# Start-up PSUM bank assignment for the Q/K projections, and the split of the first batch's pick evacuations between ScalarE and VectorE

A Trainium2 kernel in raw Bass, reviewed for correctness before it was run.

## The reference

~~~python
import numpy as np
import jax
import jax.numpy as jnp
def _softmax(x, axis=-1):
    return jax.nn.softmax(x, axis=axis)
def _gelu(x):
    return jax.nn.gelu(x, approximate=True)
def _silu(x):
    return jax.nn.silu(x)
def _sigmoid(x):
    return jax.nn.sigmoid(x)
def _layernorm(x, axis=-1, eps=1e-05):
    m = jnp.mean(x, axis=axis, keepdims=True)
    v = jnp.var(x, axis=axis, keepdims=True)
    return (x - m) / jnp.sqrt(v + eps)
def _scatter_add(tgt, idx, src, axis=0):
    return tgt.at[idx].add(src)
def _segment_sum(src, seg, n):
    return jax.ops.segment_sum(src, seg, n)
kernel_name = 'mk_decoder_preln_d1_seqx_r8_6c8fbd'
def setup_inputs(seed: int=0):
    np.random.seed(seed)
    _w = jnp.asarray
    def _rec_inputs():
        import jax
        import jax.numpy as jnp
        _rk = jax.random.key(seed)
        x = -0.0001033 + 0.9999 * jax.random.normal(jax.random.fold_in(_rk, 1), (2, 512, 128), jnp.float32)
        _lenS = 512 - jax.random.randint(jax.random.fold_in(_rk, 7), (2,), 0, max(1, 512 // 4) + 1, jnp.int32)
        _lenS2 = 32 - jax.random.randint(jax.random.fold_in(_rk, 8), (2,), 0, max(1, 32 // 4) + 1, jnp.int32)
        _ctx_1024P = jax.random.normal(jax.random.fold_in(_rk, 11), (2, 16, 128), jnp.float32)
        _ctx_1024c = jax.random.dirichlet(jax.random.fold_in(_rk, 511), 0.3 * jnp.ones((16,), jnp.float32), (2, 32))
        _ctx_1024t = jnp.einsum('bsk,bkd->bsd', _ctx_1024c, _ctx_1024P)
        _ctx_1024t = _ctx_1024t * jax.lax.rsqrt(jnp.mean(jnp.square(_ctx_1024t)) + 1e-12) * 0.953939
        ctx_1024 = -0.000292821 + 1.00034 * (_ctx_1024t + 0.3 * jax.random.normal(jax.random.fold_in(_rk, 611), (2, 32, 128), jnp.float32))
        return (x, ctx_1024)
    x, ctx_1024 = _rec_inputs()
    def _L0_attn_setup():
        import jax, jax.numpy as jnp
        import numpy as np
        B, S, D, H, R = (2, 256, 128, 16, 64)
        HD = D // H
        VOCAB = 2 * R + 1
        key = jax.random.key(seed)
        ks = jax.random.split(key, 7)
        s = 0.02
        return {'x': jax.random.normal(ks[0], (B, S, D), jnp.float32), 'W_qkv': jax.random.normal(ks[1], (D, 3 * D), jnp.float32) * s, 'b_qkv': jnp.zeros((3 * D,), jnp.float32), 'W_out': jax.random.normal(ks[2], (D, D), jnp.float32) * s, 'b_out': jnp.zeros((D,), jnp.float32), 'rel_emb_k': jax.random.normal(ks[3], (VOCAB, HD), jnp.float32) * s, 'rel_emb_v': jax.random.normal(ks[4], (VOCAB, HD), jnp.float32) * s}
    _L0_attn_all = _L0_attn_setup()
    _L0_attn_in = {k: v for k, v in _L0_attn_all.items() if k in ('W_qkv', 'b_qkv', 'W_out', 'b_out', 'rel_emb_k', 'rel_emb_v')}
    del _L0_attn_all
    def _L0_xattn_setup():
        import jax, jax.numpy as jnp
        import numpy as np
        from jax import lax
        B, T, F = (32, 128, 128)
        CONV_UNITS = 256
        SHORT_UNITS = 256
        RATE = 4
        key = jax.random.key(seed)
        k1, k2, k3 = jax.random.split(key, 3)
        inputs = jax.random.normal(k1, (B, T, F), dtype=jnp.float32)
        memory = jax.random.normal(k2, (B, CONV_UNITS + SHORT_UNITS, F), dtype=jnp.float32)
        conv_w = jax.random.normal(k3, (RATE, F, F), dtype=jnp.float32) * 0.02
        conv_b = jnp.zeros((F,), dtype=jnp.float32)
        return {'inputs': inputs, 'memory': memory, 'conv_w': conv_w, 'conv_b': conv_b, 'conv_units': CONV_UNITS, 'short_units': SHORT_UNITS, 'rate': RATE}
    _L0_xattn_all = _L0_xattn_setup()
    _L0_xattn_in = {k: v for k, v in _L0_xattn_all.items() if k in ('conv_w', 'conv_b')}
    del _L0_xattn_all
    def _L0_ffn_setup():
        import jax, jax.numpy as jnp
        import numpy as np
        D = 128
        H = 16
        DH = D // H
        DC = D // 4
        HID = 256
        G = 2
        EPG = 4
        E = G * EPG
        TOPK = 2
        EPS = 1e-06
        B, T = (2, 256)
        def _rope_sincos(t, dh):
            inv_freq = 1.0 / 10000.0 ** (jnp.arange(0, dh, 2, dtype=jnp.float32) / dh)
            ang = jnp.arange(t, dtype=jnp.float32)[:, None] * inv_freq[None, :]
            return (jnp.sin(ang), jnp.cos(ang))
        def _apply_rope(x, sin, cos):
            x1 = x[..., ::2]
            x2 = x[..., 1::2]
            r = jnp.stack([x1 * cos - x2 * sin, x1 * sin + x2 * cos], axis=-1)
            return r.reshape(x.shape)
        def _swiglu(x):
            a, b = jnp.split(x, 2, axis=-1)
            return jax.nn.silu(a) * b
        def _rmsnorm(x, w):
            return x * jax.lax.rsqrt(jnp.mean(x * x, axis=-1, keepdims=True) + EPS) * w
        key = jax.random.key(seed)
        ks = jax.random.split(key, 14)
        s = 0.02
        return {'src': jax.random.normal(ks[0], (B, T, D), jnp.float32), 'Wq': jax.random.normal(ks[1], (D, D), jnp.float32) * s, 'Wk_c': jax.random.normal(ks[2], (D, DC), jnp.float32) * s, 'Wv_c': jax.random.normal(ks[3], (D, DC), jnp.float32) * s, 'Wk': jax.random.normal(ks[4], (DC, D), jnp.float32) * s, 'Wv': jax.random.normal(ks[5], (DC, D), jnp.float32) * s, 'Wo': jax.random.normal(ks[6], (D, D), jnp.float32) * s, 'W_shared_in': jax.random.normal(ks[7], (D, 2 * HID), jnp.float32) * s, 'W_shared_out': jax.random.normal(ks[8], (HID, D), jnp.float32) * s, 'W1_shared': jax.random.normal(ks[9], (D, 2 * HID), jnp.float32) * s, 'W2_experts': jax.random.normal(ks[10], (E, HID, D), jnp.float32) * s, 'Wg_gate': jax.random.normal(ks[11], (D, G), jnp.float32) * s, 'We_gate': jax.random.normal(ks[12], (D, E), jnp.float32) * s, 'group_bias': jnp.zeros((G,), jnp.float32), 'expert_bias': jnp.zeros((E,), jnp.float32), 'norm1_w': jnp.ones((D,), jnp.float32), 'norm2_w': jnp.ones((D,), jnp.float32)}
    _L0_ffn_all = _L0_ffn_setup()
    _L0_ffn_in = {k: v for k, v in _L0_ffn_all.items() if k in ('Wq', 'Wk_c', 'Wv_c', 'Wk', 'Wv', 'Wo', 'W_shared_in', 'W_shared_out', 'W1_shared', 'W2_experts', 'Wg_gate', 'We_gate', 'group_bias', 'expert_bias', 'norm1_w', 'norm2_w')}
    del _L0_ffn_all
    return {'x': x, 'ctx_1024': ctx_1024, 'L0_attn_W_qkv': _L0_attn_in['W_qkv'], 'L0_attn_b_qkv': _L0_attn_in['b_qkv'], 'L0_attn_W_out': _L0_attn_in['W_out'], 'L0_attn_b_out': _L0_attn_in['b_out'], 'L0_attn_rel_emb_k': _L0_attn_in['rel_emb_k'], 'L0_attn_rel_emb_v': _L0_attn_in['rel_emb_v'], 'L0_xattn_conv_w': _L0_xattn_in['conv_w'], 'L0_xattn_conv_b': _L0_xattn_in['conv_b'], 'L0_ffn_Wq': _L0_ffn_in['Wq'], 'L0_ffn_Wk_c': _L0_ffn_in['Wk_c'], 'L0_ffn_Wv_c': _L0_ffn_in['Wv_c'], 'L0_ffn_Wk': _L0_ffn_in['Wk'], 'L0_ffn_Wv': _L0_ffn_in['Wv'], 'L0_ffn_Wo': _L0_ffn_in['Wo'], 'L0_ffn_W_shared_in': _L0_ffn_in['W_shared_in'], 'L0_ffn_W_shared_out': _L0_ffn_in['W_shared_out'], 'L0_ffn_W1_shared': _L0_ffn_in['W1_shared'], 'L0_ffn_W2_experts': _L0_ffn_in['W2_experts'], 'L0_ffn_Wg_gate': _L0_ffn_in['Wg_gate'], 'L0_ffn_We_gate': _L0_ffn_in['We_gate'], 'L0_ffn_group_bias': _L0_ffn_in['group_bias'], 'L0_ffn_expert_bias': _L0_ffn_in['expert_bias'], 'L0_ffn_norm1_w': _L0_ffn_in['norm1_w'], 'L0_ffn_norm2_w': _L0_ffn_in['norm2_w']}
def reference(x, ctx_1024, L0_attn_W_qkv, L0_attn_b_qkv, L0_attn_W_out, L0_attn_b_out, L0_attn_rel_emb_k, L0_attn_rel_emb_v, L0_xattn_conv_w, L0_xattn_conv_b, L0_ffn_Wq, L0_ffn_Wk_c, L0_ffn_Wv_c, L0_ffn_Wk, L0_ffn_Wv, L0_ffn_Wo, L0_ffn_W_shared_in, L0_ffn_W_shared_out, L0_ffn_W1_shared, L0_ffn_W2_experts, L0_ffn_Wg_gate, L0_ffn_We_gate, L0_ffn_group_bias, L0_ffn_expert_bias, L0_ffn_norm1_w, L0_ffn_norm2_w):
    import jax
    import jax.numpy as jnp
    def _L0_attn_ref(x, W_qkv, b_qkv, W_out, b_out, rel_emb_k, rel_emb_v):
        import jax, jax.numpy as jnp
        import numpy as np
        B, S, D, H, R = (2, 256, 128, 16, 64)
        HD = D // H
        VOCAB = 2 * R + 1
        b, s, d = x.shape
        hd = d // H
        idx = jnp.arange(s)
        dist = jnp.clip(idx[None, :] - idx[:, None], -R, R) + R
        pe_k = rel_emb_k[dist]
        pe_v = rel_emb_v[dist]
        qkv = (x @ W_qkv + b_qkv).reshape(b, s, 3, H, hd)
        qkv = jnp.transpose(qkv, (2, 0, 3, 1, 4))
        q, k, v = (qkv[0], qkv[1], qkv[2])
        q = q / jnp.sqrt(jnp.asarray(hd, x.dtype))
        score = jnp.einsum('bhqd,bhkd->bhqk', q, k) + jnp.einsum('bhqd,qkd->bhqk', q, pe_k)
        attn = jax.nn.softmax(score, axis=-1)
        ctx = jnp.einsum('bhqk,bhkd->bhqd', attn, v) + jnp.einsum('bhqk,qkd->bhqd', attn, pe_v)
        ctx = jnp.transpose(ctx, (0, 2, 1, 3)).reshape(b, s, d)
        return ctx @ W_out + b_out
    def _L0_xattn_ref(inputs, memory, conv_w, conv_b, conv_units, short_units, rate):
        import jax, jax.numpy as jnp
        import numpy as np
        from jax import lax
        B, T, F = (32, 128, 128)
        CONV_UNITS = 256
        SHORT_UNITS = 256
        RATE = 4
        b, t, f = inputs.shape
        conv_mem = memory[:, :conv_units]
        short_mem = memory[:, -short_units:]
        old_memory = short_mem[:, :t]
        compression = lax.conv_general_dilated(old_memory, conv_w, window_strides=(rate,), padding='VALID', dimension_numbers=('NWC', 'WIO', 'NWC')) + conv_b
        tc = compression.shape[1]
        new_short = jnp.concatenate([short_mem[:, t:], inputs], axis=1)
        new_conv = jnp.concatenate([conv_mem[:, tc:], compression], axis=1)
        return jnp.concatenate([new_conv, new_short], axis=1)
    def _L0_ffn_ref(src, Wq, Wk_c, Wv_c, Wk, Wv, Wo, W_shared_in, W_shared_out, W1_shared, W2_experts, Wg_gate, We_gate, group_bias, expert_bias, norm1_w, norm2_w):
        import jax, jax.numpy as jnp
        import numpy as np
        D = 128
        H = 16
        DH = D // H
        DC = D // 4
        HID = 256
        G = 2
        EPG = 4
        E = G * EPG
        TOPK = 2
        EPS = 1e-06
        B, T = (2, 256)
        def _rope_sincos(t, dh):
            inv_freq = 1.0 / 10000.0 ** (jnp.arange(0, dh, 2, dtype=jnp.float32) / dh)
            ang = jnp.arange(t, dtype=jnp.float32)[:, None] * inv_freq[None, :]
            return (jnp.sin(ang), jnp.cos(ang))
        def _apply_rope(x, sin, cos):
            x1 = x[..., ::2]
            x2 = x[..., 1::2]
            r = jnp.stack([x1 * cos - x2 * sin, x1 * sin + x2 * cos], axis=-1)
            return r.reshape(x.shape)
        def _swiglu(x):
            a, b = jnp.split(x, 2, axis=-1)
            return jax.nn.silu(a) * b
        def _rmsnorm(x, w):
            return x * jax.lax.rsqrt(jnp.mean(x * x, axis=-1, keepdims=True) + EPS) * w
        Bb, Tt, C = src.shape
        q = (src @ Wq).reshape(Bb, Tt, H, DH).transpose(0, 2, 1, 3)
        k = (src @ Wk_c @ Wk).reshape(Bb, Tt, H, DH).transpose(0, 2, 1, 3)
        v = (src @ Wv_c @ Wv).reshape(Bb, Tt, H, DH).transpose(0, 2, 1, 3)
        sin, cos = _rope_sincos(Tt, DH)
        q = _apply_rope(q, sin, cos)
        k = _apply_rope(k, sin, cos)
        attn = jnp.einsum('bhqd,bhkd->bhqk', q, k) / np.sqrt(DH).astype(np.float32)
        attn = jax.nn.softmax(attn, axis=-1)
        sa = jnp.einsum('bhqk,bhkd->bhqd', attn, v)
        sa = sa.transpose(0, 2, 1, 3).reshape(Bb, Tt, C) @ Wo
        x = _rmsnorm(src + sa, norm1_w)
        S = Bb * Tt
        flat = x.reshape(S, C)
        shared = _swiglu(flat @ W_shared_in) @ W_shared_out
        g_probs = jax.nn.softmax(flat @ Wg_gate + group_bias, -1)
        g_idx = jnp.argmax(g_probs, axis=-1)
        e_logits = flat @ We_gate + expert_bias
        e_group = jnp.arange(E) // EPG
        in_group = e_group[None, :] == g_idx[:, None]
        e_probs = jax.nn.softmax(jnp.where(in_group, e_logits, -jnp.inf), -1)
        g_prob = jnp.take_along_axis(g_probs, g_idx[:, None], axis=1)
        p_expert = e_probs * g_prob
        topv, topi = jax.lax.top_k(p_expert, TOPK)
        w = jnp.zeros((S, E), flat.dtype).at[jnp.arange(S)[:, None], topi].set(topv)
        h = _swiglu(flat @ W1_shared)
        routed = jnp.zeros_like(shared)
        for e in range(E):
            routed = routed + h @ W2_experts[e] * w[:, e:e + 1]
        out = x + (shared + routed).reshape(Bb, Tt, C)
        return _rmsnorm(out, norm2_w)
    x = x + _L0_attn_ref(_layernorm(x, axis=-1), L0_attn_W_qkv, L0_attn_b_qkv, L0_attn_W_out, L0_attn_b_out, L0_attn_rel_emb_k, L0_attn_rel_emb_v)
    x = x + _L0_xattn_ref(ctx_1024, _layernorm(x, axis=-1), L0_xattn_conv_w, L0_xattn_conv_b, 256, 256, 4)
    x = x + _L0_ffn_ref(_layernorm(x, axis=-1), L0_ffn_Wq, L0_ffn_Wk_c, L0_ffn_Wv_c, L0_ffn_Wk, L0_ffn_Wv, L0_ffn_Wo, L0_ffn_W_shared_in, L0_ffn_W_shared_out, L0_ffn_W1_shared, L0_ffn_W2_experts, L0_ffn_Wg_gate, L0_ffn_We_gate, L0_ffn_group_bias, L0_ffn_expert_bias, L0_ffn_norm1_w, L0_ffn_norm2_w)
    return x
_drawn_inputs = setup_inputs
def setup_inputs(seed=0):
    import zlib
    import numpy as np
    out = dict(_drawn_inputs(seed))
    spreads = {'L0_attn_b_qkv': (0.0, 0.1),
     'L0_attn_b_out': (0.0, 0.1),
     'L0_xattn_conv_b': (0.0, 0.781),
     'L0_ffn_group_bias': (0.0, 0.8),
     'L0_ffn_expert_bias': (0.0, 0.8),
     'L0_ffn_norm1_w': (1.0, 0.2),
     'L0_ffn_norm2_w': (1.0, 0.2)}
    factors = {'L0_attn_W_qkv': 8.0,
     'L0_attn_rel_emb_k': 8.0,
     'L0_attn_rel_emb_v': 8.0,
     'L0_ffn_Wq': 8.0,
     'L0_ffn_Wk_c': 8.0,
     'L0_ffn_Wv_c': 8.0,
     'L0_ffn_Wk': 8.0,
     'L0_ffn_Wv': 8.0,
     'L0_ffn_Wo': 8.0,
     'L0_ffn_W_shared_in': 8.0,
     'L0_ffn_W_shared_out': 8.0,
     'L0_ffn_W1_shared': 8.0,
     'L0_ffn_W2_experts': 8.0,
     'L0_ffn_Wg_gate': 8.0,
     'L0_ffn_We_gate': 8.0}
    for name, (base, spread) in spreads.items():
        noise = np.random.default_rng([zlib.crc32(name.encode()), seed]).standard_normal(out[name].shape)
        drawn = base * np.exp(spread * noise) if base else spread * noise
        out[name] = jnp.asarray(drawn.astype(out[name].dtype))
    for name, factor in factors.items():
        out[name] = (out[name] * factor).astype(out[name].dtype)
    return out
~~~

## The kernel before

This version passed the check below.

Parts that the change does not touch are left out, as marked.

~~~python
from contextlib import ExitStack
import concourse.bass as bass
from concourse import mybir
F32 = mybir.dt.float32
BF16 = mybir.dt.bfloat16
ALU = mybir.AluOpType
ACT = mybir.ActivationFunctionType
AX_X = mybir.AxisListType.X
P = 128
B, S, D, H = 2, 512, 128, 16
HD = D // H
NT = B * S // P
IT = S // P
TOK = B * S
R = 64
SLOTS = 6
KR = HD * SLOTS
KM = KR + 2
KF = KM + 3 * IT
Q_PARTS = (0, 1, 2, 0, 0, 1)
K_PARTS = (0, 0, 0, 1, 2, 1)
EXT = 512
ZERO = 255
VW = HD + 1
VROW = 2 * HD + IT
SLOTS_P = 16
FIRST_W = 64
RELS = 2 * R + 1
DC, HID, NE, NG = 32, 256, 8, 2
EPG = NE // NG
LN_EPS, RMS_EPS = 1e-5, 1e-6
Q_SCALE = float(HD) ** -0.5
XW = P // IT
PAIRS = H // 2
CTX, RATE = 32, 4
CONV = CTX // RATE
C_BQ, C_BK, C_ONE_REL, C_ONE_QK = range(4)
R_BV, R_LO, R_HI, R_BOUT, R_CONV, R_N1, R_N2 = range(7)
GROUP = 12
QK_BANKS = ((2, 3), (7, 6))
V_BANKS = (1, 7)
PAIR_BANKS = (slice(2, 4), slice(0, 2))
SCORES_AT = (15, 16, 18, 19, 21, 22, 24, 25)
BIAS_AT = (8, 11, 14, 17)
PV_AT = (22, 24, 26, 28)
CREL_AT = (29, 30, 31, 32)
PICK_ORDER = ((0, 2), (1, 3), (4, 6), (5, 7))
PAIR_ORDER = (0, 2, 1, 3, 4, 6, 5, 7)
MID_AT = (76, 124)
AGAIN_AT = (105, 115, 125, 134, 150, 158, 166, 174)
FRONT_AT = (161.5, 201.5)
LAST = 193.6
TURNS = ((0, 0), (0, 1), (1, 0), (0, 2), (1, 1), (0, 3), (1, 2), (1, 3))
def side(u):
    return -1 if u % IT < IT // 2 else 1
def second(u):
    return (1 if side(u) < 0 else 0), IT - 1
def regions(u, jt):
    lo, hi = (jt, jt + 1) if side(u) < 0 else (jt - 1, jt)
    parts = [(max(lo, 0), min(hi, IT - 1), 0), (0, lo - 1, 2), (hi + 1, IT - 1, 1)]
    return [(a, z - a + 1, c) for a, z, c in parts if z >= a]
def relative_plan():
    plan = [(-1, 0, "relk", 0, 0)]
    for n, k in enumerate((0, 1, 2)):
        plan.append((-1, 1 + n, "pick", 0, k))
    for k, t in ((3, 0), (4, 1), (5, 2), (6, 3), (7, 4)):
        plan.append((t, 3, "pick", 0, k))
    for k, t in enumerate((6, 9, 12, 13, 17, 23, 29, 34)):
        plan.append((t, 3, "pick", 1, k))
    plan += [(5, 9, "far_ones", 0, 0), (35, 9, "far_ones", 1, 0), (14, 4, "v1", 0, 0), (16, 3.5, "zero", 0, 0)]
    for u in range(NT):
# ... lines 72 to 123 left out
def build(nc, t):
    with ExitStack() as ctx:
        def sb(name, shape, dt=F32):
            return ctx.enter_context(nc.sbuf_tensor(name, shape, dt))
# ... lines 128 to 189 left out
        cos, sin = spare[:, 0:S], spare[:, S:2 * S]
        w_q, w_o = spare[:, 1024:1152], spare[:, 1152:1280]
        w_kc, w_vc = spare[:, 1280:1312], spare[:, 1312:1344]
        w_k, w_v = spare[0:DC, 1344:1472], spare[0:DC, 1472:1600]
        w_gate, b_gate = spare[:, 1600:1610], spare[:, 1610:1620]
        tri = spare[:, 1620:1636]
        w_qs, w_ks = spare[:, 1636:1764], spare[0:DC, 1764:1892]
        w_conv = spare[:, 1892:2404].rearrange("p (r o) -> p r o", r=RATE)
        hid = [[a[:, 1024 * w:1024 * w + 1024].rearrange("p (k t) -> p k t", k=2) for w in range(2)] for a in (rel_v[:, 0:2048], part_sb[:, 0:2048])]
        staged = part_sb[:, 2048:3072].rearrange("p (t d) -> p t d", d=D)
        gsc = [eb[:, 3328 + 512 * b:3840 + 512 * b] for b in range(B)]
        silu = eb[:, 4352:5376].rearrange("p (r t) -> p r t", r=2)
        odd_sum = eb[:, 5376:5632].rearrange("p (r d) -> p r d", r=2)
        squares = eb[:, 5632:6656].rearrange("p (t d) -> p t d", d=D)
        ps = ctx.enter_context(nc.psum_tensor("ps", [P, 8, 512], F32))
        plan = relative_plan()
        ring, uses, pair = bank_uses(plan)
        def picks_of(k):
            return k // 4, PICK_ORDER[k % 4]
        def col0(u):
            return S * (u % NT // IT) + P * (u % IT)
        def again_of(k):
            return TURNS[k][0], PICK_ORDER[TURNS[k][1]]
        turns = [step for step in plan if step[0] in ("pick", "again")]
        def filled(kind, u, n):
            of_k, two = picks_of(n) if kind == "pick" else again_of(n)
            return of_k, [(k_op if of_k else q_op)[:, p, u * S:u * S + S] for p in two]
        def by_groups(a):
            return a.rearrange("r (s i x) -> r i s x", s=IT, i=IT), lambda b: b.rearrange("r (i s x) -> r i s x", s=IT, i=IT)
        def tiles_of(b):
            return slice(IT * b, IT * b + IT)
        def halves(v):
            return v.rearrange("p (a t) -> p a t", a=2)
        names = """
            ld_x0 ld_x1 ld_id ld_wq ld_sel ld_rel ld_w ld_wide ld_spare
            ln_std powers_set ln_out bn_done aggr_done xT_psum xT_ready
            wq_ready idbf_ready qk_psum v_psum first_part vf_ready v_clear v_ones v_ready ld_mask
            split_done rel_split relv_ready swapped_ready xb_ready memT_clear
            picked bank_full bank_free pair_full pair_free rel_top far_split
            rel_row0 rel_row1 qk_row0 qk_row1 far_row0 far_row1 far_one scaled
            pv_zero pv_done ctx_ready far_sums num_ready ctxn_ready crel_done turned
            aggr2_done root_done ln2_out ln3_out shift_in x_shifted rot_done part_ready q_split k_split
            sq_done rms_std rms_out group_sub group_exp expert_sub expert_exp gate_ready
            silu_done ffn_added sq2_done rms2_std rms2_out
            dve pool out_ready out_done""".split()
        sm = {n: ctx.enter_context(nc.semaphore(n)) for n in names}
        block = ctx.enter_context(nc.Block())
        ld_x = ("ld_x0", "ld_x1")
        rel_row, qk_row, far_row = ("rel_row0", "rel_row1"), ("qk_row0", "qk_row1"), ("far_row0", "far_row1")
        def other_parts(eng, link, n, b):
            f, r, o = rotated[n][b], halves(rest2[:, n, :]), parts[n][:, :, b * S:b * S + S]
            eng.wait_ge(sm["rot_done"], 2 * b + n + 1)
            eng.wait_ge(sm["part_ready"], 2 * b + n + 1)
            link(eng.tensor_tensor(r, f, halves(o[:, 0, :]), ALU.subtract))
            link(eng.tensor_copy(o[:, 1, :], rest2[:, n, :]))
            eng.tensor_tensor(o[:, 2, :], rest2[:, n, :], o[:, 1, :], ALU.subtract).then_inc(sm["q_split" if n == 0 else "k_split"], 1)
        @block.sync
        def _(sp):
# ... lines 248 to 250 left out
            sp.dma_start(w_qkv[:, :], t["w_qkv"]).then_inc(sm["ld_wq"], 16)
            sp.dma_start(cols[:, :], t["cols"]).then_inc(sm["ld_wq"], 16)
            sp.dma_start(sel[:, :, :, :], t["sel"]).then_inc(sm["ld_sel"], 16)
            for u in range(2):
# ... lines 255 to 266 left out
            for kind, u, n in plan:
                if kind == "far_ones":
                    sp.wait_ge(sm["pair_free"], pair[("pick", u, 7)] + 1)
                    sp.wait_ge(sm["picked"], turns.index(("pick", u, 7)) + 1)
                    for e in range(2):
                        sp.dma_start(k_op[64 * e + KM:64 * e + KF, :, u * S:u * S + S], t["far_one"]).then_inc(sm["far_one"], 16)
# ... lines 273 to 310 left out
        def _(pool):
# ... lines 312 to 328 left out
            pool.tensor_scalar(w_qkv[:, 0:D], w_qkv[:, 0:D], Q_SCALE, None, ALU.mult).then_inc(sm["wq_ready"], 1)
            pool.tensor_scalar(cols[:, C_BQ:C_BQ + 1], cols[:, C_BQ:C_BQ + 1], Q_SCALE, None, ALU.mult).then_inc(sm["wq_ready"], 1)
            for b in range(B):
                pool.wait_ge(sm["aggr_done"], b + 1)
# ... lines 333 to 343 left out
            def values(b):
                pool.wait_ge(sm["vf_ready"], b + 1)
                row = rows[:, R_BV, :]
                add = bass.AP(row.tensor, row.offset, [row.ap[0], [0, IT], [HD, H], [1, HD]])
# ... lines 348 to 421 left out
            for kind, u, p in plan:
# ... lines 423 to 447 left out
                if kind == "far":
                    f, m, r, o = ends[:, u, :, :], m_rel_bf[:, u, :], far_rest[:, :, :], far_bf[:, u, :, :, :, :]
                    by_e = lambda a: a.rearrange("q c (e p) -> q c e p", e=2)
                    pool.wait_ge(sm["rel_top"], u + 1)
                    pool.wait_ge(sm["pair_free"], pair[("rel", u, 2)] + 1)
                    link(pool.tensor_tensor(f, f, bass.AP(m.tensor, m.offset, [m.ap[0], [0, 2], [1, H]]), ALU.subtract))
                    link(pool.tensor_copy(o[:, :, :, 0, :], by_e(f)))
# ... lines 455 to 457 left out
                if kind == "fin" and u < NT:
                    s2, lo = far_sum[:, :, :], rows[:, R_LO, 0:HD]
                    pool.wait_ge(sm["far_sums"], u + 1)
                    link(pool.tensor_tensor(far_u[:, :, :, :], bass.AP(s2.tensor, s2.offset, [s2.ap[0], [2, H], [1, 2], [0, HD]]),
                                            bass.AP(lo.tensor, lo.offset, [lo.ap[0], [0, H], [D, 2], [1, HD]]), ALU.mult))
                    pool.wait_ge(sm["pair_free"], pair[(kind, u, p)] + 1)
                    link(pool.tensor_tensor(num[:, :, :], num[:, :, :], far_u[:, :, 0, :], ALU.add))
                    pool.tensor_tensor(num[:, :, :], num[:, :, :], far_u[:, :, 1, :], ALU.add).then_inc(sm["num_ready"], 1)
                if kind == "scores" and u < NT:
                    n = PAIRS * u + p
                    first, tiles = second(u)
                    pair_of = arena[:, 1024 * (n % SLOTS_P):1024 * (n % SLOTS_P) + 1024]
                    beside = (P if side(u) > 0 else XW)
                    on0 = bass.AP(pair_of.tensor, pair_of.offset, [pair_of.ap[0], [512, 2], [P + XW, IT], [1, XW]])
                    on1 = bass.AP(pair_of.tensor, pair_of.offset + beside, [pair_of.ap[0], [512, 2], [P + XW, tiles], [1, XW]])
                    pool.wait_ge(sm["bank_free"], max(ring[(kind, u, p)], ring[("bias", u, 3)]) + 2)
                    pool.tensor_tensor(on0, on0, eb0[u % 2][:, p], ALU.mult)
                    pool.tensor_tensor(on1, on1, eb1[u % 2][:, p], ALU.mult).then_inc(sm["scaled"], 1)
        @block.scalar
        def _(act):
            def copy_xT(n):
                for c in range(2):
                    act.wait_ge(sm["xT_psum"], NT * n + 4 * c + 4)
                    act.activation(xnT[:, 512 * c:512 * c + 512], ps[:, c, :], ACT.Identity).then_inc(sm["xT_ready"], 1)
            copy_xT(0)
            act.wait_ge(sm["wq_ready"], 2)
            for b in range(B):
                for n in range(2):
                    act.wait_ge(sm["qk_psum"], 2 * b + n + 1)
                    act.activation(parts[n][:, 0, b * S:b * S + S], ps[:, QK_BANKS[b][n], :], ACT.Identity, bias=cols[:, C_BQ + n:C_BQ + n + 1]
                                   ).then_inc(sm["first_part"], 1)
            act.wait_ge(sm["v_psum"], 1)
            act.activation(v_f32[:, 0:S], ps[:, V_BANKS[0], :], ACT.Identity).then_inc(sm["vf_ready"], 1)
            def emptied(kind, u, n, k=0):
                act.wait_ge(sm["bank_full"], ring[(kind, u, n)] + k + 1)
                return uses[ring[(kind, u, n)] + k][0]
            for kind, u, n in plan:
                if kind == "relk":
                    bank = emptied(kind, u, n)
                    act.activation(rel_k[:, :], ps[:, bank, :], ACT.Identity, bias=cols[:, C_ONE_REL:C_ONE_REL + 1]).then_inc(sm["bank_free"], 1)
                if kind == "v1":
                    act.wait_ge(sm["v_psum"], 2)
                    act.activation(v_f32[:, S:2 * S], ps[:, V_BANKS[1], :], ACT.Identity).then_inc(sm["vf_ready"], 1)
                if kind in ("pick", "again"):
                    of_k, (into, _) = filled(kind, u, n)
                    k = pair[(kind, u, n)]
                    act.wait_ge(sm["pair_full"], k + 1)
                    got = ps[:, PAIR_BANKS[k % 2].start, :]
                    if of_k:
                        act.activation(into, got, ACT.Identity, bias=cols[:, C_ONE_QK:C_ONE_QK + 1]).then_inc(sm["picked"], 1)
                    elif kind == "pick":
                        into, same = by_groups(into)
                        act.activation(into, same(got), ACT.Identity).then_inc(sm["picked"], 1)
                    else:
                        act.activation(into, got, ACT.Identity).then_inc(sm["picked"], 1)
                if kind in ("rel_rows", "qk_rows"):
                    k, arrived = ((0, rel_row), (1, qk_row))[kind == "qk_rows"]
                    bank = emptied(kind, u, n)
                    if u >= 2:
                        act.wait_ge(sm[arrived[u % 2]], 16 * (u // 2))
                    act.activation(neg_mT[:, k, u % 2, :], ps[0:H, bank, 0:P], ACT.Identity, scale=-1.0).then_inc(sm["bank_free"], 1)
                if kind == "far_rows":
                    bank = emptied(kind, u, n)
                    if u >= 2:
                        act.wait_ge(sm[far_row[u % 2]], 160 * (u // 2))
                    act.activation(farT[:, u % 2, :], ps[0:2 * 3 * H, bank, 0:P], ACT.Identity).then_inc(sm["bank_free"], 1)
                if kind == "bias":
                    which, xg = divmod(n, 2)
                    for e in range(2):
                        bank = emptied(kind, u, n, e)
                        if u >= 2:
                            act.wait_ge(sm["scaled"], PAIRS * (u - 1))
                        dst, tiles = ((eb0, IT), (eb1, IT - 1))[which]
                        act.activation(dst[u % 2][:, :, e, :, 16 * xg:16 * xg + 16],
                                       ps[:, bank, 0:16 * PAIRS * tiles].rearrange("y (x a i) -> y a i x", x=16, a=PAIRS), ACT.Exp
                                       ).then_inc(sm["bank_free"], 1)
                if kind == "scores":
                    k = PAIRS * u + n
                    if k == PAIRS:
                        act.wait_ge(sm["v_ready"], 2)
                    for e in range(2):
                        bank = emptied(kind, u, n, e)
# ... lines 540 to 544 left out
                if kind == "ctx":
                    if u < NT:
                        act.wait_ge(sm["crel_done"], 4 * u + 4)
                    else:
                        act.wait_ge(sm["pv_done"], 4 * u + 4)
                    if u >= 2:
                        act.wait_ge(sm["pair_full"], pair[("fin", u - 2, 0)] + 1)
                        act.wait_ge(sm["turned"], min(u - 1, NT))
                    act.activation(ctx1[:, u % 2, :], ps[:, 7, :], ACT.Identity).then_inc(sm["ctx_ready"], 1)
                if kind == "back" and u < NT:
                    bank = emptied(kind, u, n)
                    b, s = divmod(u, IT)
                    act.activation(xnT[:, S * b:S * b + S].rearrange("c (i s a x) -> c s a i x", i=IT, s=IT, a=4)[:, s],
                                   ps[:, bank, 0:P].rearrange("c (a i x) -> c a i x", i=IT, a=4), ACT.Identity).then_inc(sm["bank_free"], 1)
                if kind == "back" and u >= NT:
                    bank = emptied(kind, u, n)
                    act.activation(xnT[:, col0(u):col0(u) + P], ps[:, bank, 0:P], ACT.Identity).then_inc(sm["bank_free"], 1)
                if kind == "w_cT":
                    bank = emptied(kind, u, n)
                    act.wait_ge(sm["pair_full"], pair[("pick", 1, 7)] + 1)
                    act.activation(w_cT, ps[0:DC, bank, 0:2 * D].rearrange("r (n i) -> r n i", n=2), ACT.Identity).then_inc(sm["bank_free"], 1)
                if kind == "w_full":
                    bank = emptied(kind, u, n)
                    act.activation(w_full, ps[:, bank, 0:3 * D].rearrange("i (n o) -> i n o", n=3), ACT.Identity).then_inc(sm["bank_free"], 1)
                if kind == "mem":
                    bank = emptied(kind, u, n)
# ... lines 571 to 574 left out
                if kind == "xT":
                    bank = emptied(kind, u, n)
                    act.activation(xnT[:, S * u:S * u + S], ps[:, bank, :], ACT.Identity).then_inc(sm["bank_free"], 1)
                if kind == "v2":
                    bank = emptied(kind, u, n)
                    act.activation(v_sb[:, tiles_of(u), :, :].rearrange("p t h w -> p (t h) w")[:, :, HD:2 * HD],
                                   ps[:, bank, :].rearrange("p (n d) -> p n d", d=HD), ACT.Identity).then_inc(sm["bank_free"], 1)
                if kind == "split":
                    act.wait_ge(sm["rot_done"], 2 * u + n + 1)
                    act.activation(halves(parts[n][:, 0, S * u:S * u + S]), rotated[n][u], ACT.Identity).then_inc(sm["part_ready"], 1)
                if kind == "square":
                    act.wait_ge(sm["pair_free"], pair[("y2", u, 0)] + 1)
                    for tt in range(IT * u, IT * u + IT):
                        act.activation(squares[:, tt, :], xn[:, tt, :], ACT.Square, accum_out=mv[:, tt, 0:1]).then_inc(sm["sq_done"], 1)
                if kind == "gate":
                    bank = emptied(kind, u, n)
                    act.activation(gsc[u][:, 0:10 * IT], ps[:, bank, 0:10 * IT], ACT.Identity).then_inc(sm["bank_free"], 1)
                if kind == "group_exp":
                    act.wait_ge(sm["group_sub"], u + 1)
# ... lines 594 to 597 left out
                if kind == "mlp":
                    k = IT * u + n
                    act.wait_ge(sm["pair_full"], pair[(kind, u, n)] + 1)
                    if k >= 2:
                        act.wait_ge(sm["pair_free"], pair[(kind, (k - 2) // IT, (k - 2) % IT)] + 1)
                    act.activation(silu[:, k % 2, :], ps[:, PAIR_BANKS[pair[(kind, u, n)] % 2].start, :], ACT.Silu).then_inc(sm["silu_done"], 1)
                if kind == "square2":
                    act.wait_ge(sm["ffn_added"], u + 1)
                    act.activation(squares[:, u, :], xn[:, u, :], ACT.Square, accum_out=mv[:, u, 1:2]).then_inc(sm["sq2_done"], 1)
        @block.vector
        def _(dve):
# ... lines 609 to 627 left out
                    dve.tensor_scalar(xn[:, tt, :], x[:, tt, :], mv[:, tt, 0:1], rstd[:, tt:tt + 1],
                                      ALU.subtract, ALU.mult).then_inc(sm["ln_out"], 1)
            def counted(ins):
                chain[0] += 1
                ins.then_inc(sm["dve"], 1)
                return chain[0]
            for b in range(B):
                cs = slice(b * S, b * S + S)
                done = []
                for n in range(2):
                    dve.wait_ge(sm["first_part"], 2 * b + n + 1)
                    done.append(counted(dve.scalar_tensor_tensor(rest_of[n][b], ps[:, QK_BANKS[b][n], :], cols[:, C_BQ + n:C_BQ + n + 1],
                                                                 parts[n][:, 0, cs], ALU.add, ALU.subtract)))
                for n in range(2):
                    dve.wait_ge(sm["dve"], done[n])
                    done.append(counted(dve.tensor_copy(parts[n][:, 1, cs], rest_of[n][b])))
                for n in range(2):
                    dve.wait_ge(sm["dve"], done[2 + n])
                    dve.tensor_tensor(parts[n][:, 2, cs], rest_of[n][b], parts[n][:, 1, cs], ALU.subtract).then_inc(sm["split_done"], 1)
            for kind, u, n in plan:
                if (kind, u, n) in pair:
                    k = pair[(kind, u, n)]
                    banks = PAIR_BANKS[k % 2]
                    dve.wait_ge(sm["pair_full"], k + 1)
                if kind in ("pick", "again"):
                    of_k, (_, into) = filled(kind, u, n)
                    got = ps[:, banks.start + 1, :]
                    if of_k:
                        dve.tensor_scalar(into, got, cols[:, C_ONE_QK:C_ONE_QK + 1], None, ALU.add).then_inc(sm["pair_free"], 1)
                    elif kind == "pick":
                        into, same = by_groups(into)
                        dve.tensor_copy(into, same(got)).then_inc(sm["pair_free"], 1)
                    else:
                        dve.tensor_copy(into, got).then_inc(sm["pair_free"], 1)
                if kind == "norm" and n >= 2 and u == 0:
                    dve.wait_ge(sm["root_done"], n - 1)
                    if n == 3:
                        dve.wait_ge(sm["shift_in"], 96)
                    for tt in range(IT * u, IT * u + IT):
                        dve.tensor_scalar(xn[:, tt, :], x[:, tt, :], mv[:, tt, 0:1], rstd[:, tt:tt + 1],
                                          ALU.subtract, ALU.mult).then_inc(sm[("ln2_out", "ln3_out")[n - 2]], 1)
                if kind == "rel":
                    nh = min(3, PAIRS - 3 * n)
                    found = ps[:, banks, 0:nh * RELS].rearrange("q e (h c) -> q e h c", h=nh)
                    top = m_rel[:, u, :].rearrange("q (e h) -> q e h", e=2)
                    far = ends[:, u, :, :].rearrange("q c (e h) -> q e h c", e=2)
                    first = counted(dve.tensor_reduce(top[:, :, 3 * n:3 * n + nh], found, AX_X, ALU.max))
                    for e in range(2):
                        i = dve.tensor_copy(far[:, e, 3 * n:3 * n + nh, :], found[:, e, :, 0:RELS:2 * R])
                        if e == 0:
                            counted(i)
                        else:
                            i.then_inc(sm["pair_free"], 1)
                    if n == 2:
                        dve.wait_ge(sm["dve"], first)
                        dve.tensor_copy(m_rel_bf[:, u, :], m_rel[:, u, :]).then_inc(sm["rel_top"], 1)
                if kind == "max":
                    dve.tensor_reduce(m_qk[:, u % NT, n:H:PAIRS], ps[:, banks, :], AX_X, ALU.max).then_inc(sm["pair_free"], 1)
                if kind == "zero":
                    dve.wait_ge(sm["vf_ready"], 2)
                    dve.memset(ps[:, 7, :], 0.0).then_inc(sm["pv_zero"], 1)
                if kind == "turn":
                    dve.wait_ge(sm["ctx_ready"], u + 1)
                    dve.transpose(crelT[:, :, :].rearrange("q h r -> q (h r)"), ctx1[:, u % 2, :]).then_inc(sm["turned"], 1)
                if kind == "fin" and u >= NT:
# ... lines 693 to 697 left out
                    dve.tensor_tensor(ctxn[:, u % 2, :].rearrange("q (h d) -> q h d", d=HD), got[:, :, HD:2 * HD],
                                      bass.AP(rs.tensor, rs.offset, [rs.ap[0], [1, H], [0, HD]]), ALU.mult).then_inc(sm["pair_free"], 1)
                if kind == "fin" and u < NT:
                    got = ps[:, banks.start, :].rearrange("q (h r) -> q h r", r=32)
# ... lines 702 to 707 left out
                    dve.wait_ge(sm["turned"], u + 1)
                    dve.tensor_tensor(num[:, :, :], got[:, :, HD:2 * HD], crelT[:, :, 0:HD], ALU.add).then_inc(sm["pair_free"], 1)
                    dve.wait_ge(sm["dve"], one)
                    dve.tensor_reduce(far_sum[:, :, :], far_t[:, :, :, :], AX_X, ALU.add).then_inc(sm["far_sums"], 1)
# ... lines 712 to 719 left out
                if kind == "y":
                    if u == 0:
                        dve.wait_ge(sm["xb_ready"], 1)
                    xb = x[:, tiles_of(u), :]
                    dve.tensor_tensor(xb, ps[:, banks.start, :].rearrange("q (t d) -> q t d", d=D), xb, ALU.add).then_inc(sm["pair_free"], 1)
                if kind == "stat":
                    if n == 0:
                        dve.wait_ge(sm["pair_free"], pair[("y", u, 0)] + 1)
                    else:
                        dve.wait_ge(sm["x_shifted"], u + 1)
# ... lines 730 to 737 left out
                if kind == "conv":
                    last = slice(P - 32, P)
                    dve.tensor_tensor(x[last, IT * u + 1, :], ps[last, banks.start, 0:D], x[last, IT * u + 1, :], ALU.add).then_inc(sm["pair_free"], 1)
                if kind == "shifted":
                    dve.wait_ge(sm["pair_free"], pair[("conv", u, 0)] + 1)
                    dve.wait_ge(sm["shift_in"], 96 * (u + 1))
                    dve.tensor_tensor(x[:, tiles_of(u), :], x[:, tiles_of(u), :], shifted[:, :, :], ALU.add).then_inc(sm["x_shifted"], 1)
                if kind == "proj":
                    scale, f, r = (Q_SCALE, 1.0)[n], rotated[n][u], halves(rest2[:, n, :])
                    dve.scalar_tensor_tensor(f, halves(ps[:, banks.start, :]), scale, halves(cos), ALU.mult, ALU.mult)
                    dve.scalar_tensor_tensor(r, halves(ps[:, banks.start + 1, :]), scale, halves(sin), ALU.mult, ALU.mult).then_inc(sm["pair_free"], 1)
                    dve.wait_ge(sm["pair_free"], k + 1)
                    dve.tensor_tensor(f, f, r, ALU.add).then_inc(sm["rot_done"], 1)
                if kind == "split" and (u == 0 or n == 1):
                    other_parts(dve, link, n, u)
                if kind in ("y2", "shared"):
                    xb = xn[:, tiles_of(u), :]
                    dve.tensor_tensor(xb, ps[:, banks.start, :].rearrange("q (t d) -> q t d", d=D), xb, ALU.add).then_inc(sm["pair_free"], 1)
                if kind == "rms":
                    dve.wait_ge(sm["rms_std"], u + 1)
# ... lines 758 to 760 left out
                if kind == "mlp":
                    w, z = divmod(n, 2)
                    dve.wait_ge(sm["silu_done"], IT * u + n + 1)
                    dve.tensor_tensor(hid[u][w][:, z, :], ps[:, banks.start + 1, :], silu[:, n % 2, :], ALU.mult
                                      ).then_inc(sm["pair_free"], 1)
                if kind == "expert":
                    tt = IT * u + n
# ... lines 768 to 774 left out
                    dve.wait_ge(sm["gate_ready"], u + 1)
                    dve.wait_ge(sm["pair_free"], pair[("shared", u, 0)] + 1)
                    link2(dve.tensor_scalar(acc2, expert(1), gate[:, n, 1:2], None, ALU.mult))
                    for e in (0, 3, 2, 5, 4, 7):
                        a = acc2 if e % 2 else acc
                        link2(dve.scalar_tensor_tensor(a, expert(e), gate[:, n, e:e + 1], a, ALU.mult, ALU.add))
                    dve.scalar_tensor_tensor(acc, expert(6), gate[:, n, 6:7], acc, ALU.mult, ALU.add).then_inc(sm["pair_free"], 1)
                    dve.wait_ge(sm["pair_free"], k + 1)
                    dve.tensor_tensor(acc, acc, acc2, ALU.add).then_inc(sm["ffn_added"], 1)
                if kind == "rms2":
# ... lines 785 to 788 left out
        def _(pe):
# ... lines 790 to 792 left out
            pe.wait_ge(sm["ld_id"], 16)
            for _ in range(12):
                pe.matmul(ps[:, 2, 0:P], ident[:, :], ident[:, :], start=True, stop=True)
            pe.wait_ge(sm["ld_sel"], 16)
            for b in range(B):
                for tt in range(IT * b, IT * b + IT):
                    pe.wait_ge(sm["ln_out"], tt + 1)
                    pe.transpose(ps[:, b, (tt % IT) * P:(tt % IT) * P + P], xn[:, tt, :], ident[:, :]).then_inc(sm["xT_psum"], 1)
                    busy(2, 1)
            pe.wait_ge(sm["wq_ready"], 2)
            for b in range(B):
                pe.wait_ge(sm["xT_ready"], b + 1)
                for n in range(2):
                    pe.matmul(ps[:, QK_BANKS[b][n], :], w_qkv[:, n * D:n * D + D], xnT[:, b * S:b * S + S],
                              start=True, stop=True).then_inc(sm["qk_psum"], 1)
            def values(b):
                for it in range(IT):
                    tt = IT * b + it
                    i = pe.matmul(ps[:, V_BANKS[b], it * P:it * P + P], xnT[:, tt * P:tt * P + P], w_qkv[:, 2 * D:3 * D],
                                  start=True, stop=True)
                i.then_inc(sm["v_psum"], 1)
            values(0)
            def bank_of(kind, u, n, k=0):
                use = ring[(kind, u, n)] + k
                bank, before = uses[use]
                if before is not None:
                    pe.wait_ge(sm["bank_free"], before + 1)
                elif bank == 6:
                    pe.wait_ge(sm["split_done"], 4)
                return bank
            before = sorted(pair, key=pair.get)
            def came(turn):
                pe.wait_ge(sm["pair_free"], pair[turn] + 1)
                pe.wait_ge(sm["picked"], turns.index(turn) + 1)
            for kind, u, n in plan:
                b = u % NT // IT
                if (kind, u, n) in pair:
                    k = pair[(kind, u, n)]
                    banks = PAIR_BANKS[k % 2]
                    if k >= 2:
                        pe.wait_ge(sm["pair_free"], k - 1)
                        if before[k - 2][0] in ("pick", "again"):
                            pe.wait_ge(sm["picked"], turns.index(before[k - 2]) + 1)
                    else:
                        pe.wait_ge(sm[("split_done", "vf_ready")[k]], (2, 1)[k])
                if kind == "relk":
                    pe.wait_ge(sm["rel_split"], 1)
                    bank = bank_of(kind, u, n)
                    for part in range(3):
                        i = pe.matmul(ps[:, bank, :], sel[0:2 * HD, 3 + part, 0, :], relk_parts[:, part, :], start=(part == 0), stop=(part == 2))
                    i.then_inc(sm["bank_full"], 1)
                if kind == "v1":
                    pe.wait_ge(sm["split_done"], 3)
                    values(1)
                if kind in ("pick", "again"):
                    of_k, two = picks_of(n) if kind == "pick" else again_of(n)
                    if kind == "pick":
                        if u == 0 and n == 0:
                            busy(banks.start, 6)
                        pe.wait_ge(sm["split_done"], 2 * u + of_k + 1)
                    else:
                        pe.wait_ge(sm["k_split" if of_k else "q_split"], u + 1)
                    busy(banks.start, 1)
                    for part in range(3):
                        for e, p in enumerate(two):
                            r = slice(32 * (p // 2), 32 * (p // 2) + 32)
                            i = pe.matmul(ps[:, banks.start + e, :], sel[r, 3 * of_k + part, p % 2, :], parts[of_k][r, part, u * S:u * S + S],
                                          start=(part == 0), stop=(part == 2))
                    i.then_inc(sm["pair_full"], 1)
                if kind == "rel":
                    nh = min(3, PAIRS - 3 * n)
                    if u % IT == 0:
                        came(("pick", b, (1, 3, 3)[n]))
                    for j in range(nh):
                        for e in range(2):
# ... lines 868 to 891 left out
                if kind == "qk_rows":
                    pe.wait_ge(sm["pair_free"], max(pair[("max", u, p)] for p in range(PAIRS)) + 1)
                    bank = bank_of(kind, u, n)
                    pe.transpose(ps[0:H, bank, 0:P], m_qk[:, u % NT, :], ident[:, :]).then_inc(sm["bank_full"], 1)
# ... lines 896 to 969 left out
                if kind == "back":
                    if u < NT:
                        pe.wait_ge(sm["ctxn_ready"], u + 1)
                    else:
                        pe.wait_ge(sm["pair_free"], pair[("fin", u, 0)] + 1)
                    bank = bank_of(kind, u, n)
                    pe.transpose(ps[:, bank, 0:P], xn[:, u, :] if u < NT else ctxn[:, u % 2, :], ident[:, :]).then_inc(sm["bank_full"], 1)
                if kind == "w_cT":
                    pe.wait_ge(sm["swapped_ready"], 4)
# ... lines 979 to 988 left out
                if kind in ("y", "y2"):
                    pe.wait_ge(sm["bank_free"], ring[("back", IT * u + IT - 1 + (NT if kind == "y2" else 0), 0)] + 1)
                    if u == 0:
                        pe.wait_ge(sm["ld_w"], 32)
# ... lines 993 to 1040 left out
                if kind == "shared":
                    pe.wait_ge(sm["pair_free"], pair[("mlp", u, 1)] + 1)
                    for it in range(IT):
                        for k in range(2):
# ... lines 1045 to 1047 left out
                if kind == "expert":
                    pe.wait_ge(sm["pair_free"], pair[("mlp", u, 3)] + 1)
                    for c in range(2):
                        for k in range(2):
# ... lines 1052 to 1054 left out
def kernel(**inputs):
# ... lines 1056 to 1064 left out
    angle = np.tile(np.repeat(freq, 2), H)[:, None] * np.arange(S, dtype=np.float32)[None, :]
# ... lines 1066 to 1080 left out
    arrays = {
# ... lines 1082 to 1089 left out
        "rows": np.ascontiguousarray(np.stack([bqkv[2 * D:], np.tile(relv[0], H), np.tile(relv[2 * R], H), a["L0_attn_b_out"],
# ... lines 1091 to 1105 left out
    t = {n: nc.dram_tensor("in_" + n, v.shape, mybir.dt.from_np(v.dtype), kind="ExternalInput").ap() for n, v in arrays.items()}
    t["out"] = nc.dram_tensor("out", (B, S, D), F32, kind="ExternalOutput").ap()
# ... lines 1108 to 1111 left out
~~~

## The change

The change shortens the start of the attention phase. The Q and K projections move to banks 2, 6, 7 and 5, so the first pick pair (banks 2 and 3) waits for the end of the first batch's Q split and no longer for the end of K's. For the first batch's picks from the third onward, ScalarE evacuates both banks of the pair while VectorE is still busy splitting, and VectorE only advances `pair_free` to keep the pair numbering intact.

~~~diff
--- before.py
+++ after.py
@@ -36,9 +36,9 @@
 CONV = CTX // RATE
 C_BQ, C_BK, C_ONE_REL, C_ONE_QK = range(4)
 R_BV, R_LO, R_HI, R_BOUT, R_CONV, R_N1, R_N2 = range(7)
 GROUP = 12
-QK_BANKS = ((2, 3), (7, 6))
+QK_BANKS = ((2, 6), (7, 5))
 V_BANKS = (1, 7)
 PAIR_BANKS = (slice(2, 4), slice(0, 2))
 SCORES_AT = (15, 16, 18, 19, 21, 22, 24, 25)
 BIAS_AT = (8, 11, 14, 17)
@@ -213,8 +213,10 @@
         turns = [step for step in plan if step[0] in ("pick", "again")]
         def filled(kind, u, n):
             of_k, two = picks_of(n) if kind == "pick" else again_of(n)
             return of_k, [(k_op if of_k else q_op)[:, p, u * S:u * S + S] for p in two]
+        def act_alone(kind, u, n):
+            return kind == "pick" and u == 0 and n >= 2
         def by_groups(a):
             return a.rearrange("r (s i x) -> r i s x", s=IT, i=IT), lambda b: b.rearrange("r (i s x) -> r i s x", s=IT, i=IT)
         def tiles_of(b):
             return slice(IT * b, IT * b + IT)
@@ -498,19 +500,21 @@
                 if kind == "v1":
                     act.wait_ge(sm["v_psum"], 2)
                     act.activation(v_f32[:, S:2 * S], ps[:, V_BANKS[1], :], ACT.Identity).then_inc(sm["vf_ready"], 1)
                 if kind in ("pick", "again"):
-                    of_k, (into, _) = filled(kind, u, n)
+                    of_k, both = filled(kind, u, n)
                     k = pair[(kind, u, n)]
                     act.wait_ge(sm["pair_full"], k + 1)
-                    got = ps[:, PAIR_BANKS[k % 2].start, :]
-                    if of_k:
-                        act.activation(into, got, ACT.Identity, bias=cols[:, C_ONE_QK:C_ONE_QK + 1]).then_inc(sm["picked"], 1)
-                    elif kind == "pick":
-                        into, same = by_groups(into)
-                        act.activation(into, same(got), ACT.Identity).then_inc(sm["picked"], 1)
-                    else:
-                        act.activation(into, got, ACT.Identity).then_inc(sm["picked"], 1)
+                    for e, into in enumerate(both if act_alone(kind, u, n) else both[:1]):
+                        got = ps[:, PAIR_BANKS[k % 2].start + e, :]
+                        if of_k:
+                            i = act.activation(into, got, ACT.Identity, bias=cols[:, C_ONE_QK:C_ONE_QK + 1])
+                        elif kind == "pick":
+                            into, same = by_groups(into)
+                            i = act.activation(into, same(got), ACT.Identity)
+                        else:
+                            i = act.activation(into, got, ACT.Identity)
+                    i.then_inc(sm["picked"], 1)
                 if kind in ("rel_rows", "qk_rows"):
                     k, arrived = ((0, rel_row), (1, qk_row))[kind == "qk_rows"]
                     bank = emptied(kind, u, n)
                     if u >= 2:
@@ -651,9 +655,11 @@
                     dve.wait_ge(sm["pair_full"], k + 1)
                 if kind in ("pick", "again"):
                     of_k, (_, into) = filled(kind, u, n)
                     got = ps[:, banks.start + 1, :]
-                    if of_k:
+                    if act_alone(kind, u, n):
+                        dve.sem_inc(sm["pair_free"], 1)
+                    elif of_k:
                         dve.tensor_scalar(into, got, cols[:, C_ONE_QK:C_ONE_QK + 1], None, ALU.add).then_inc(sm["pair_free"], 1)
                     elif kind == "pick":
                         into, same = by_groups(into)
                         dve.tensor_copy(into, same(got)).then_inc(sm["pair_free"], 1)
@@ -816,10 +822,10 @@
                 use = ring[(kind, u, n)] + k
                 bank, before = uses[use]
                 if before is not None:
                     pe.wait_ge(sm["bank_free"], before + 1)
-                elif bank == 6:
-                    pe.wait_ge(sm["split_done"], 4)
+                elif bank in (5, 6):
+                    pe.wait_ge(sm["split_done"], (4, 2)[bank - 5])
                 return bank
             before = sorted(pair, key=pair.get)
             def came(turn):
                 pe.wait_ge(sm["pair_free"], pair[turn] + 1)
@@ -833,9 +839,9 @@
                         pe.wait_ge(sm["pair_free"], k - 1)
                         if before[k - 2][0] in ("pick", "again"):
                             pe.wait_ge(sm["picked"], turns.index(before[k - 2]) + 1)
                     else:
-                        pe.wait_ge(sm[("split_done", "vf_ready")[k]], (2, 1)[k])
+                        pe.wait_ge(sm[("split_done", "vf_ready")[k]], 1)
                 if kind == "relk":
                     pe.wait_ge(sm["rel_split"], 1)
                     bank = bank_of(kind, u, n)
                     for part in range(3):
~~~

## The check

The check is the build for the chip, then a run in the instruction-level simulator with its race detector on. The run must end, and the outputs must be finite and agree with the reference within bounds. The ways it can end:

A. it passes
B. a data race: two accesses to the same memory (SBUF, PSUM or DRAM) that nothing orders, a PSUM bank conflict among them
C. a semaphore race: a wait that different increments can meet, or an increment or clear that is not ordered with a wait and can change what the wait sees
D. deadlock or hang: instructions wait on each other for ever, whether the build finds the cycle, the simulator stops, or the run times out
E. NaN or inf turns up in an output or on the way
F. wrong values: finite, but they differ from the reference by more than the check allows
G. a read of memory that was never written or still holds another tile's data, or an access out of bounds
H. the build refuses the kernel: no space, an operand or instruction that the hardware rules do not allow, or a check of the builder such as low-precision accumulation
I. the chip stops the program with an error

## The review, before the run

**Moved projection banks.** Batch 0 now uses banks 2 and 6, batch 1 banks 7 and 5.
- Pair 0 writes banks 2 and 3. Only bank 2 holds a projection, and its VectorE read precedes the first `split_done` increment, so a wait of 1 is enough.
- `parts[0]` is complete at that count: ScalarE's part 0, the copy and the subtract all precede it. The pick's own wait, `2 * u + of_k + 1`, is also 1.
- Pair 1 still waits `vf_ready` 1 for bank 1. Bank 0 was released by `xT_ready` 2.
- `(4, 2)[bank - 5]` gives bank 5 the value 4 (batch 1 K) and bank 6 the value 2 (batch 0 K). Both are right.
- `values(1)` into bank 7 still waits `split_done` 3, which is batch 1 Q.
- No cycle arises. VectorE finishes all four splits before its plan loop, and the PE, ScalarE and GpSimd work they depend on also precedes the loop.

**ScalarE picks.** `act_alone` covers batch 0, n = 2..7. The loop writes both destinations from banks `start` and `start + 1`, with the same bias and the same `by_groups` layout as before. `picked` rises once, on the last activation, so `turns.index(...) + 1` still counts correctly. Values and shapes are unchanged.

**Reuse of those banks.** For pair k, PE waits `pair_free` ≥ k − 1. When pair k − 2 was a pick, PE also waits for `picked`. `came` and the `far_ones` DMA wait on both semaphores. The early `pair_free` of an act-alone pick is therefore covered for its own banks and its own outputs.

**Least trusted: `dve.sem_inc(sm["pair_free"], 1)`.** Every other visible increment of `pair_free` is attached to a VectorE engine instruction and fires at that instruction's completion. This one stands alone. The Trainium skill's PSUM page says that semaphore operations run on the sequencer, which waits only until earlier instructions are dispatched, and that a trailing increment does not signal completion.

With numbers:
- Picks 0, 1 and 2 are pairs 0, 1 and 2.
- Pick 1 ends on VectorE with `dve.tensor_copy(into, same(got)).then_inc(sm["pair_free"], 1)`, reading bank 1.
- VectorE's sequencer then meets the wait `pair_full` ≥ 3 and the bare increment for pick 2.
- `pair_full` 3 needs PE's pick 2, which needed only `pair_free` ≥ 1 and `picked` ≥ 1. It is ordered after pick 0's copy and not after pick 1's.
- PE's pair 3 rewrites banks 0 and 1 after `pair_free` ≥ 2 and `picked` ≥ 2.
- `pair_free` = 2 can be pick 0 plus pick 1's copy, or pick 0 plus pick 2's bare increment.
- `picked` ≥ 2 covers only ScalarE's read of bank 0, so nothing then orders pick 1's VectorE read of bank 1.

The usual timing hides this. Six 512-column matmuls normally outlast one 512-element copy. The order is still not enforced, and a detector that asks which increments can satisfy a wait should object.

The same pattern could be tighter if a `rel` pair falls between batch 0 picks. Its VectorE work is a reduction of up to 774 PSUM elements and two copies. PE's reuse of a `rel` pair's banks has no `picked` wait to back it up. The plan lines that would settle this placement are not shown.

**What would make it pass.** If the simulator treats the bare increment as in order with earlier VectorE completions, every remaining wait holds and the values are unchanged. The existing code waits on `dve` and `pair_free` between dependent VectorE instructions, which suggests that program order alone is not counted as completion.

If the ambiguous wait is not reported itself, the next visible result would be PE writing against VectorE reading in a pair bank.

A 0.35, B 0.11, C 0.47, D 0.02, E 0.01, F 0.01, G 0.01, H 0.01, I 0.01

Forecast: C

## The result

The version failed with a semaphore race.

~~~text
SemaphoreRace: DVE (I-2341) increments semaphore 136:pair_free from 2 to 3 and is not ordered after PE (I-3353)'s wait for it >= 2, which can be met by DVE (I-2339) (incremented it to 2) and also by this update: on hardware the wait may pass after either.
~~~

## The repair

A later version passed the same check. Against the failing version:

~~~diff
--- before.py
+++ after.py
@@ -651,18 +651,19 @@
             for kind, u, n in plan:
                 if (kind, u, n) in pair:
                     k = pair[(kind, u, n)]
                     banks = PAIR_BANKS[k % 2]
                     dve.wait_ge(sm["pair_full"], k + 1)
                 if kind in ("pick", "again"):
                     of_k, (_, into) = filled(kind, u, n)
                     got = ps[:, banks.start + 1, :]
                     if act_alone(kind, u, n):
+                        dve.wait_ge(sm["pair_free"], k)
                         dve.sem_inc(sm["pair_free"], 1)
                     elif of_k:
                         dve.tensor_scalar(into, got, cols[:, C_ONE_QK:C_ONE_QK + 1], None, ALU.add).then_inc(sm["pair_free"], 1)
                     elif kind == "pick":
                         into, same = by_groups(into)
                         dve.tensor_copy(into, same(got)).then_inc(sm["pair_free"], 1)
                     else:
                         dve.tensor_copy(into, got).then_inc(sm["pair_free"], 1)
                 if kind == "norm" and n >= 2 and u == 0:
~~~

## Why

The fault is the new branch `dve.sem_inc(sm["pair_free"], 1)` under `if act_alone(kind, u, n):`. Before the change, a pick raised `pair_free` from the VectorE instruction that evacuated the second bank of its pair, so the increment came at that instruction's completion. For batch 0's picks with n ≥ 2 it became a bare increment with only `dve.wait_ge(sm["pair_full"], k + 1)` before it. That wait is about PE. It says nothing about VectorE's copy for the pair just before.

The first plan entries put picks 0, 1 and 2 of batch 0 straight after `relk`, and they appear to be pairs 0, 1 and 2. The numbers in the message fit that:

1. Pick 0's copy raises `pair_free` to 1.
2. Pick 1's `tensor_copy` reads bank 1 and should raise it to 2. This is the increment that the message gives to I-2339.
3. Pick 2 is the first with `act_alone` true. Its bare increment raises the count from 2 to 3, which is I-2341.

PE's wait for `pair_free` ≥ 2 is what `pe.wait_ge(sm["pair_free"], k - 1)` gives for k = 3. PE may then rewrite banks 0 and 1, which pair 1 used. Pick 2 needs only `pair_free` ≥ 1 and `picked` ≥ 1 on PE. `pair_full` = 3 can therefore arrive while pick 1's copy is still outstanding. If the bare increment lands first, the count reaches 2 without that copy, and PE's wait passes for the wrong reason. The other wait, on `picked`, covers only ScalarE's half of pick 1, in bank 0.

The version before the change shows that the bare form is what matters. There, pick 2's increment was also not ordered after PE's wait for 2. It was attached to a `tensor_copy` behind pick 1's `tensor_copy` on the same engine, and that version passed. Two attached increments on VectorE are evidently taken in order. A bare increment is not taken as coming after the earlier instruction's completion.

The repair is one line, `dve.wait_ge(sm["pair_free"], k)`, before the bare increment. For pick 2, k is 2, so VectorE holds its increment until pick 1's copy has brought the count to 2. From then on only I-2339's counterpart can bring the count from 1 to 2. The bare increment can no longer stand in for it. Each visible pair raises `pair_free` once, so the same line makes every act-alone increment follow all k earlier ones.

This is a cure. It supplies the missing order between pick 1's read of bank 1 and PE's rewrite. It cannot deadlock on its own, because the k increments it waits for all come earlier in VectorE's program.

The new `QK_BANKS`, the thresholds for banks 5 and 6, the pair wait lowered to 1 and the ScalarE loop over both banks have nothing to do with the message. The passing version keeps them all.

The evidence does not settle whether I-3353 is pair 3's wait or a `came` wait for pick 1, which also asks for 2. The way the count can reach 2 too early is the same for both; a `came` wait guards the read of pick 1's output rather than the rewrite of its banks. The check reported one race. Whether later act-alone picks would have been reported in the failing version is not shown.

## On a chip

It could do harm on a chip: by the Trainium skill's PSUM page a semaphore operation runs on the sequencer and can fire while an earlier engine instruction is still in flight, so PE could write bank 1 while VectorE still reads it, which that page lists as a bank collision with wrong data. By the code, pick 1's single copy would have to outlast PE's matmuls for pick 2, so it would probably be rare; no chip run is shown.

## The review in hindsight

The review was right. The deciding step was to single out the increment that stood alone and ask what value 2 could be made of: "`pair_free` = 2 can be pick 0 plus pick 1's copy, or pick 0 plus pick 2's bare increment." That is the tool's message in other words. It also saw that `picked` covers only ScalarE's bank, so no second wait closes the gap.

One supporting argument was indirect. The review took the waits "between dependent VectorE instructions" as a sign that program order is not counted as completion. Those waits order data inside the engine, and do not show how a bare increment is treated against an attached one. Better evidence stood in the diff. The passing version had an attached increment at the same place in VectorE's program, with the same missing order against PE's wait. What the change altered at that place was that the copy went to ScalarE and the increment lost the instruction it was attached to. Setting the two side by side, with the PSUM page's rule, would have supported more than 0.47 for C, and less for A.

## What to carry to other kernels

When work moves off an engine but its semaphore count must stay in step, compare the bare increment with the attached one it replaces. In this check the attached VectorE increment was taken as coming after the engine's earlier attached increment, and the bare one was not. For each wait below the new value, ask whether the bare increment could arrive before an earlier one and meet that wait. Here, waiting for the full previous count before the bare increment restored the order and passed the check.
